# A change to a kernel

A Trainium2 kernel in raw Bass. Each change is traced through the code before it is run; then its result is given, and at the end why.

## The inputs

From the reference program:

~~~python
kernel_name = 'mk_dlrm_tower_d1_rec_r8_87b1d5'
~~~

The reference program's inputs, by name, type and shape:

~~~text
dense_ctx: float32 [512, 16]
ids: int32 [512, 40]
tbl_0: float32 [12500, 64]
tbl_1: float32 [1250, 64]
tbl_2: float32 [1000, 64]
tbl_3: float32 [1000, 64]
tbl_4: float32 [1250, 64]
tbl_5: float32 [1000, 64]
tbl_6: float32 [1000, 64]
tbl_7: float32 [12500, 64]
tbl_8: float32 [1000, 64]
tbl_9: float32 [125000, 64]
tbl_10: float32 [1250, 64]
tbl_11: float32 [1250, 64]
tbl_12: float32 [1000, 64]
tbl_13: float32 [1250, 64]
tbl_14: float32 [1250, 64]
tbl_15: float32 [125000, 64]
tbl_16: float32 [12500, 64]
tbl_17: float32 [12500, 64]
tbl_18: float32 [125000, 64]
tbl_19: float32 [12500, 64]
tbl_20: float32 [1000, 64]
tbl_21: float32 [1250, 64]
tbl_22: float32 [1250, 64]
tbl_23: float32 [1000, 64]
tbl_24: float32 [1250, 64]
tbl_25: float32 [1000, 64]
tbl_26: float32 [12500, 64]
tbl_27: float32 [1250, 64]
tbl_28: float32 [1000, 64]
tbl_29: float32 [12500, 64]
tbl_30: float32 [1250, 64]
tbl_31: float32 [1000, 64]
tbl_32: float32 [1250, 64]
tbl_33: float32 [1250, 64]
tbl_34: float32 [1000, 64]
tbl_35: float32 [1000, 64]
tbl_36: float32 [1000, 64]
tbl_37: float32 [1250, 64]
tbl_38: float32 [1250, 64]
tbl_39: float32 [1250, 64]
W_top1: float32 [796, 512]
b_top1: float32 [512]
W_top2: float32 [512, 256]
b_top2: float32 [256]
W_top3: float32 [256, 1]
L0_rec_W: float32 [780, 64, 64]
~~~

## The kernel

This version passes the check below.

~~~python
from contextlib import ExitStack
import numpy as np
import concourse.bass as bass
from concourse import mybir
F32 = mybir.dt.float32
I32 = mybir.dt.int32
ALU = mybir.AluOpType
ACT = mybir.ActivationFunctionType
P = 128
BATCH = 512
BT = BATCH // P
FIELDS = 40
DIM = 64
HALF = DIM // 2
DENSE = 16
PAIRS = FIELDS * (FIELDS - 1) // 2
KP = FIELDS // 2
QUADS = FIELDS // 4
H1, H2 = 512, 256
BLOCKS = 4
PER_CHUNK = 16
FETCHED_AT = (0, 16)
LOOKED_UP = 2
CODE_RING = 7
G_RING = 4
E_RING = 6
W_RING = 12
P_RING = 8
STEPS = 3
LAG = 7
AHEAD = 1
GATHER_LEAD = 12
PARAMS_AT = 12
def pair(i, j):
    return i * FIELDS - i * (i + 1) // 2 + j - i - 1
def plan_groups():
    groups = []
    for k in reversed(range(KP)):
        groups += [(k, M) for M in range(k // 2 + 1, QUADS)]
        if k % 2 == 0:
            groups.append((k, None))
    first = [(KP - 4, None), (KP - 2, None)]
    return first + [g for g in groups if g not in first]
GROUPS = plan_groups()
NG = len(GROUPS)
NU = NG // 2
CHUNKS = -(-NG // PER_CHUNK)
LAST_ROWS = 2 * (NG - PER_CHUNK * (CHUNKS - 1))
DENSE_AT = 32 * (BLOCKS - 1) + LAST_ROWS
ADDED = [n for n, (_, M) in enumerate(GROUPS) if M is not None and n >= 20 and n // 2 % 2 == 1]
def arrival(k):
    return KP - 1 - k
def pairs_of(n):
    k, M = GROUPS[n]
    return [[k, k], [k, k]] if M is not None else [[k + 1, k], [k, k]]
def first_group(u):
    return next((n for n, (k, _) in enumerate(GROUPS) if arrival(k) >= u), NG)
def last_group(u):
    return max(n for n in range(NG) for ks in pairs_of(n) for k in ks if arrival(k) == u)
SPLIT_FIRST = (0, 2, 3, 1)
FIRST = len(SPLIT_FIRST)
def place(u):
    return SPLIT_FIRST.index(u) if u < FIRST else u
def slot_of(k):
    return arrival(k) % E_RING
def order():
    u = 0
    for n in range(NG):
        while u < KP and first_group(u) - AHEAD <= n:
            yield "fields", u
            u += 1
        yield "group", n
def table_split(rows):
    used = max(d for d in range(1, P + 1) if rows % d == 0)
    return used, rows // used
def tower_kernel(nc, w_units, ids, ids_by_field, tables, dense, w1, b1, w2, b2, w3, out):
    with ExitStack() as ctx:
        def sb(name, shape, dt=F32):
            return ctx.enter_context(nc.sbuf_tensor(name, shape, dt))
        def ps(name, shape, dt=F32):
            return ctx.enter_context(nc.psum_tensor(name, shape, dt))
        def sem(name):
            return ctx.enter_context(nc.semaphore(name))
        ids_sb = sb("ids_sb", [P, FIELDS * BT], I32)
        ident = sb("ident", [P, P])
        looked_up = [2 * (KP - 1 - u) + f for u in range(LOOKED_UP) for f in range(2)]
        splits = {f: table_split(tables[f].shape[0]) for f in looked_up}
        first_row = sb("first_row", [P, len(looked_up)], I32)
        first_row_f = sb("first_row_f", [P, len(looked_up)])
        halves = sb("halves", [P, 62])
        quads = sb("quads", [P, 60])
        rows = sb("rows", [P, G_RING, BT, 2 * DIM])
        E = sb("E", [P, E_RING, BATCH])
        E4 = sb("E4", [P, QUADS, 2, BATCH])
        w_sb = sb("w_sb", [P, W_RING, BLOCKS * P])
        prod = sb("prod", [P, P_RING, 2, 2, BATCH])
        scratch = prod[:].rearrange("p a s b n -> p (a s b n)")
        small, at = {}, 0
        for f in looked_up:
            used, c = splits[f]
            small[f] = scratch[0:used, at:at + c * DIM].rearrange("p (c n) -> p c n", c=c)
            at += c * DIM
        ids_wide = scratch[:, at:at + len(looked_up) * BATCH].bitcast(I32).rearrange(
            "p (f n) -> p f n", f=len(looked_up))
        at += len(looked_up) * BATCH
        codes = scratch[:, at:at + CODE_RING * BATCH].rearrange(
            "p (c n) -> p c n", c=CODE_RING)
        z = sb("z", [P, CHUNKS, BATCH])
        w1_sb = sb("w1_sb", [P, CHUNKS, H1])
        w2_sb = sb("w2_sb", [P, H1 // P, H2])
        w3_sb = sb("w3_sb", [P, H2 // P])
        b1_sb = sb("b1_sb", [P, H1 // P])
        b2_sb = sb("b2_sb", [P, H2 // P])
        y_sb = sb("y_sb", [1, BATCH])
        h1 = E[:, 0:H1 // P, :]
        h2 = E[:, H1 // P:H1 // P + H2 // P, :]
        ps_t = ps("ps_t", [P, STEPS, 2, BATCH])
        ps_e = ps("ps_e", [P, BATCH])
        ps_z = ps("ps_z", [P, BATCH])
        free = [(2 * NG + s) % STEPS for s in range(STEPS)]
        h1_bank = [ps_e[:], ps_t[:, free[0], 0, :], ps_t[:, free[0], 1, :], ps_t[:, free[1], 0, :]]
        h2_bank = [ps_t[:, free[1], 1, :], ps_t[:, free[2], 0, :]]
        y_bank = ps_t[:, free[2], 1, :]
        e_bank = [ps_e[:], ps_t[:, STEPS - 1, 0, :], ps_t[:, STEPS - 1, 1, :]] + [ps_e[:]] * (KP - 3)
        ids_loaded = sem("ids_loaded")
        params_loaded = sem("params_loaded")
        wide_loaded = [sem(f"wide_loaded{u}") for u in range(LOOKED_UP)]
        small_loaded = {f: sem(f"small_loaded{f}") for f in looked_up}
        first_row_ready = sem("first_row_ready")
        first_row_cast = sem("first_row_cast")
        code_ready = sem("code_ready")
        code_used = sem("code_used")
        ident_zeroed = sem("ident_zeroed")
        ident_ready = sem("ident_ready")
        sums_zeroed = sem("sums_zeroed")
        sums_ready = sem("sums_ready")
        rows_loaded = [sem(f"rows_loaded{i}") for i in range(G_RING)]
        transposed = sem("transposed")
        e_copied = sem("e_copied")
        e4_placed = [sem(f"e4_placed{u}") for u in range(KP)]
        w_loaded = [sem(f"w_loaded{i}") for i in range(W_RING)]
        step_done = sem("step_done")
        product_ready = sem("product_ready")
        halves_added = sem("halves_added")
        two_reduced = sem("two_reduced")
        z_copied = sem("z_copied")
        z_tail_copied = sem("z_tail_copied")
        h1_summed = sem("h1_summed")
        h1_ready = sem("h1_ready")
        h2_summed = sem("h2_summed")
        h2_ready = sem("h2_ready")
        y_summed = sem("y_summed")
        y_ready = sem("y_ready")
        stored = sem("stored")
        code_list = [[(f, c) for c in range(max(splits[f][1] for f in looked_up[2 * u:2 * u + 2]))
                      for f in looked_up[2 * u:2 * u + 2] if c < splits[f][1]] for u in range(LOOKED_UP)]
        def wait_rows(eng, u):
            g = u - LOOKED_UP
            eng.wait_ge(rows_loaded[g % G_RING], 16 * 2 * BT * (g // G_RING + 1))
        block = ctx.enter_context(nc.Block())
        @block.sync
        def _(sp):
            sp.dma_start(ids_sb[:], ids).then_inc(ids_loaded, 16)
            for u in range(LOOKED_UP):
                sp.dma_start(ids_wide[:, 2 * u:2 * u + 2, :], ids_by_field[None, looked_up[2 * u]:looked_up[2 * u] + 2, :].
                             to_broadcast([P, 2, BATCH])).then_inc(wide_loaded[u], 16)
                for f in looked_up[2 * u:2 * u + 2]:
                    sp.dma_start(small[f], tables[f].rearrange("(p c) n -> p c n", p=splits[f][0])).then_inc(
                        small_loaded[f], 16)
            def load_params():
                for c in range(CHUNKS):
                    sp.dma_start(w1_sb[:, c, :], w1[c]).then_inc(params_loaded, 16)
                sp.dma_start(z[DENSE_AT:DENSE_AT + DENSE, CHUNKS - 1, :], dense).then_inc(params_loaded, 16)
                sp.dma_start(w2_sb[:], w2).then_inc(params_loaded, 16)
                sp.dma_start(w3_sb[:], w3).then_inc(params_loaded, 16)
                sp.dma_start(b1_sb[:], b1).then_inc(params_loaded, 16)
                sp.dma_start(b2_sb[:], b2).then_inc(params_loaded, 16)
            def load_weights(m):
                if m >= W_RING:
                    sp.wait_ge(step_done, 4 * (m - W_RING) + 4)
                sp.dma_start(w_sb[:, m % W_RING, :], w_units[m]).then_inc(w_loaded[m % W_RING], 16)
            for m in range(W_RING):
                load_weights(m)
            for kind, at in order():
                if kind == "fields":
                    if at == PARAMS_AT:
                        load_params()
                elif at % 2 == 1 and at // 2 + W_RING < NU:
                    load_weights(at // 2 + W_RING)
            sp.wait_ge(y_ready, 1)
            sp.dma_start(out, y_sb[:]).then_inc(stored, 16)
            sp.wait_ge(stored, 16)
        @block.gpsimd
        def _(pool):
            pool.memset(ident[:], 0.0).then_inc(ident_zeroed, 1)
            pool.wait_ge(ident_zeroed, 1)
            pool.affine_select(out=ident[:], in_=ident[:], compare_op=ALU.not_equal, fill=1.0, base=0,
                               pattern=[[-1, P]], channel_multiplier=1).then_inc(ident_ready, 1)
            for i, f in enumerate(looked_up):
                pool.iota(first_row[:, i:i + 1], pattern=[[0, 1]], base=0,
                          channel_multiplier=splits[f][1]).then_inc(first_row_ready, 1)
            pool.wait_ge(ids_loaded, 16)
            def gather(u):
                k = KP - 1 - u
                g = u - LOOKED_UP
                if g >= G_RING:
                    pool.wait_ge(transposed, g - G_RING + 1)
                for f in range(2):
                    for b in range(BT):
                        col = (2 * k + f) * BT + b
                        pool.indirect_dma_start(
                            rows[:, g % G_RING, b, f * DIM:(f + 1) * DIM], None, tables[2 * k + f],
                            bass.IndirectOffsetOnAxis(ap=ids_sb[:, col:col + 1], axis=0),
                        ).then_inc(rows_loaded[g % G_RING], 16)
            def add_halves(n):
                pool.wait_ge(product_ready, 2 * n + 2)
                pool.tensor_tensor(prod[:, n % P_RING, 0, :, :], prod[:, n % P_RING, 0, :, :],
                                   prod[:, n % P_RING, 1, :, :], ALU.add).then_inc(halves_added, 1)
            u = LOOKED_UP
            for n in range(NG):
                while u < KP and first_group(u) <= n + GATHER_LEAD:
                    gather(u)
                    u += 1
                if n in ADDED:
                    add_halves(n)
        @block.scalar
        def _(act):
            def copy_fields(u):
                k = KP - 1 - u
                if u < LOOKED_UP:
                    act.wait_ge(code_used, sum(len(codes_of) for codes_of in code_list[:u + 1]))
                else:
                    act.wait_ge(transposed, u - LOOKED_UP + 1)
                if u >= E_RING:
                    act.wait_ge(product_ready, 2 * last_group(u - E_RING) + 2)
                    act.wait_ge(e4_placed[u - E_RING], 64)
                act.activation(E[:, slot_of(k), :], e_bank[u], ACT.Copy).then_inc(e_copied, 1)
                if k < 2:
                    return
                act.wait_ge(e_copied, place(u) + 1)
                for f in range(2):
                    for h in range(2):
                        to, of = (2 * (k % 2) + f) * HALF, f * DIM + h * HALF
                        act.dma_start(E4[to:to + HALF, k // 2, h, :], E[of:of + HALF, slot_of(k), :]).then_inc(
                            e4_placed[u], 16)
            def copy_z(c):
                act.wait_ge(two_reduced, PER_CHUNK // 2 * (c + 1))
                act.activation(z[:, c, :], ps_z[:], ACT.Copy).then_inc(z_copied, 1)
            for u in SPLIT_FIRST:
                copy_fields(u)
            for kind, at in order():
                if kind == "fields":
                    if at >= FIRST:
                        copy_fields(at)
                elif at % 2 == 1 and at > LAG and (at - LAG + 2) % PER_CHUNK == 0:
                    copy_z((at - LAG) // PER_CHUNK)
            copy_z(CHUNKS - 2)
            act.wait_ge(two_reduced, NU)
            top = 32 * (BLOCKS - 1)
            act.activation(z[0:top, CHUNKS - 1, :], ps_z[0:top, :], ACT.Copy).then_inc(z_copied, 1)
            act.wait_ge(params_loaded, 16 * (CHUNKS + 5))
            for m in range(H1 // P):
                act.wait_ge(h1_summed, m + 1)
                act.activation(h1[:, m, :], h1_bank[m], ACT.Relu, bias=b1_sb[:, m:m + 1]).then_inc(h1_ready, 1)
            for m in range(H2 // P):
                act.wait_ge(h2_summed, m + 1)
                act.activation(h2[:, m, :], h2_bank[m], ACT.Relu, bias=b2_sb[:, m:m + 1]).then_inc(h2_ready, 1)
            act.wait_ge(y_summed, 1)
            act.activation(y_sb[:], y_bank[0:1, :], ACT.Copy).then_inc(y_ready, 1)
        @block.vector
        def _(dve):
            dve.memset(halves[:], 0.0).then_inc(sums_zeroed, 1)
            dve.memset(quads[:], 0.0).then_inc(sums_zeroed, 1)
            dve.wait_ge(sums_zeroed, 2)
            for h in range(2):
                dve.memset(halves[h * DIM:(h + 1) * DIM, 30 + h:31 + h], 1.0).then_inc(sums_ready, 1)
            for t in range(4):
                dve.memset(quads[t * HALF:(t + 1) * HALF, 28 + t:29 + t], 1.0).then_inc(sums_ready, 1)
            dve.wait_ge(first_row_ready, len(looked_up))
            dve.tensor_copy(first_row_f[:], first_row[:]).then_inc(first_row_cast, 1)
            dve.wait_ge(first_row_cast, 1)
            def encode(u):
                before = sum(len(codes_of) for codes_of in code_list[:u])
                dve.wait_ge(wide_loaded[u], 16)
                for j, (f, c) in enumerate(code_list[u], start=before):
                    if j >= CODE_RING:
                        dve.wait_ge(code_used, j - CODE_RING + 1)
                    used, i = splits[f][0], looked_up.index(f)
                    dve.tensor_scalar(codes[0:used, j % CODE_RING, :], ids_wide[0:used, i, :], float(c),
                                      first_row_f[0:used, i:i + 1], ALU.subtract, ALU.is_equal).then_inc(
                                          code_ready, 1)
            def multiply(n):
                k, M = GROUPS[n]
                if n >= P_RING:
                    dve.wait_ge(two_reduced, (n - P_RING) // 2 + 1)
                if M is None:
                    dve.wait_ge(e_copied, max(place(arrival(k)), place(arrival(k + 1))) + 1)
                elif k == 2 * M - 1:
                    for m in (2 * M, 2 * M + 1):
                        dve.wait_ge(e4_placed[arrival(m)], 64)
                for s in range(2):
                    if M is not None:
                        multiplier = E4[:, M, s, None, :].to_broadcast([P, 2, BATCH])
                    elif s == 0:
                        multiplier = E[:, slot_of(k + 1):slot_of(k + 1) + 2, :]
                    else:
                        multiplier = E[:, slot_of(k + 1), None, :].to_broadcast([P, 2, BATCH])
                    dve.wait_ge(step_done, 2 * n + s + 1)
                    dve.tensor_tensor(prod[:, n % P_RING, s, :, :], ps_t[:, (2 * n + s) % STEPS, :, :], multiplier,
                                      ALU.mult).then_inc(product_ready, 1)
            for u in range(LOOKED_UP):
                encode(u)
            for n in range(NG):
                multiply(n)
            dve.wait_ge(two_reduced, NU)
            top = 32 * (BLOCKS - 1)
            dve.tensor_copy(z[top:top + LAST_ROWS, CHUNKS - 1, :],
                            ps_z[top:top + LAST_ROWS, :]).then_inc(z_tail_copied, 1)
        @block.tensor
        def _(pe):
            def look_up_fields(u):
                before = sum(len(codes_of) for codes_of in code_list[:u])
                for j, (f, c) in enumerate(code_list[u], start=before):
                    if u == 1 and j - before in FETCHED_AT:
                        transpose_fields(LOOKED_UP + FETCHED_AT.index(j - before))
                    if c == 0:
                        pe.wait_ge(small_loaded[f], 16)
                    pe.wait_ge(code_ready, j + 1)
                    half = f % 2 * DIM
                    pe.matmul(e_bank[u][half:half + DIM, :], small[f][:, c, :],
                              codes[0:splits[f][0], j % CODE_RING, :],
                              start=(c == 0), stop=(c == splits[f][1] - 1)).then_inc(code_used, 1)
            def transpose_fields(u):
                wait_rows(pe, u)
                if u >= 3:
                    pe.wait_ge(e_copied, u if u > 3 else 1)
                for b in range(BT):
                    last = pe.transpose(e_bank[u][:, b * P:(b + 1) * P], rows[:, (u - LOOKED_UP) % G_RING, b, :],
                                        ident[:])
                last.then_inc(transposed, 1)
            def products(n):
                m = n // 2
                if n % 2 == 0:
                    pe.wait_ge(w_loaded[m % W_RING], 16 * (m // W_RING + 1))
                pe.wait_ge(e_copied, max(place(arrival(k)) for ks in pairs_of(n) for k in ks) + 1)
                for s in range(2):
                    step = 2 * n + s
                    if step == STEPS - 1:
                        pe.wait_ge(e_copied, FIRST)
                    if step >= STEPS:
                        pe.wait_ge(product_ready, step - STEPS + 1)
                    for j in range(2):
                        at, col = j * DIM, (n % 2 * 2 + s) * P
                        last = pe.matmul(ps_t[:, step % STEPS, j, :], w_sb[at:at + DIM, m % W_RING, col:col + P],
                                         E[at:at + DIM, slot_of(pairs_of(n)[s][j]), :], start=True, stop=True)
                    last.then_inc(step_done, 1)
            def reduce_two(n):
                c, q = divmod(n // 2, PER_CHUNK // 2)
                if c >= 1 and q == 0:
                    pe.wait_ge(z_copied, c)
                for g in (n, n + 1):
                    pe.wait_ge(product_ready, 2 * g + 2)
                    if g in ADDED:
                        pe.wait_ge(halves_added, ADDED.index(g) + 1)
                for s in range(2):
                    for g in (n, n + 1):
                        if s == 1 and g in ADDED:
                            continue
                        if GROUPS[g][1] is None:
                            ones = halves[:, 30 - 4 * q - 2 * s:62 - 4 * q - 2 * s]
                        else:
                            ones = quads[:, 28 - 4 * q:60 - 4 * q]
                        for j in range(2):
                            to = 32 * (2 * (g % 2) + j)
                            last = pe.matmul(ps_z[to:to + 32, :], ones, prod[:, g % P_RING, s, j, :],
                                             start=(q == 0 and s == 0),
                                             stop=((q == PER_CHUNK // 2 - 1 or n == NG - 2)
                                                   and (s == 1 or g in ADDED)))
                last.then_inc(two_reduced, 1)
            pe.wait_ge(ident_ready, 1)
            pe.wait_ge(sums_ready, 6)
            for u in range(LOOKED_UP):
                look_up_fields(u)
            for kind, at in order():
                if kind == "fields":
                    if at >= FIRST:
                        transpose_fields(at)
                else:
                    products(at)
                    if at >= LAG and at % 2 == 1:
                        reduce_two(at - LAG)
            def sum_h1(m, c0, c1):
                for c in range(c0, c1):
                    used = DENSE_AT + DENSE if c == CHUNKS - 1 else P
                    last = pe.matmul(h1_bank[m], w1_sb[0:used, c, m * P:(m + 1) * P], z[0:used, c, :],
                                     start=(c == 0), stop=(c == CHUNKS - 1))
                return last
            reduce_two(NG - 6)
            pe.wait_ge(params_loaded, 16 * (CHUNKS + 5))
            pe.wait_ge(z_copied, CHUNKS - 2)
            pe.wait_ge(e_copied, KP)
            sum_h1(0, 0, CHUNKS - 2)
            reduce_two(NG - 4)
            sum_h1(0, CHUNKS - 2, CHUNKS - 1)
            pe.wait_ge(product_ready, 2 * NG - 2)
            sum_h1(1, 0, CHUNKS - 1)
            reduce_two(NG - 2)
            for m in range(2, H1 // P):
                sum_h1(m, 0, CHUNKS - 1)
            pe.wait_ge(z_copied, CHUNKS)
            pe.wait_ge(z_tail_copied, 1)
            for m in range(H1 // P):
                sum_h1(m, CHUNKS - 1, CHUNKS).then_inc(h1_summed, 1)
            for c in range(H1 // P):
                pe.wait_ge(h1_ready, c + 1)
                for m in range(H2 // P):
                    last = pe.matmul(h2_bank[m], w2_sb[:, c, m * P:(m + 1) * P], h1[:, c, :],
                                     start=(c == 0), stop=(c == H1 // P - 1))
                    if c == H1 // P - 1:
                        last.then_inc(h2_summed, 1)
            for c in range(H2 // P):
                pe.wait_ge(h2_ready, c + 1)
                last = pe.matmul(y_bank[0:1, :], w3_sb[:, c:c + 1], h2[:, c, :],
                                 start=(c == 0), stop=(c == H2 // P - 1))
            last.then_inc(y_summed, 1)
def z_rows():
    at = np.full((CHUNKS, P), -1)
    for n, (k, M) in enumerate(GROUPS):
        for j in range(2):
            row = at[n // PER_CHUNK, 32 * (2 * (n % 2) + j) + 4 * (n // 2 % (PER_CHUNK // 2)):][:4]
            if M is not None:
                row[:] = [pair(2 * k + j, 4 * M + t) for t in range(4)]
            else:
                row[1 - j] = pair(2 * k + 2, 2 * k + 3) if j == 0 else pair(2 * k, 2 * k + 1)
                row[2:] = [pair(2 * k + j, 2 * k + 2), pair(2 * k + j, 2 * k + 3)]
    at[CHUNKS - 1, DENSE_AT:DENSE_AT + DENSE] = PAIRS + np.arange(DENSE)
    return at
def weight_index():
    d, e = np.arange(DIM)[:, None], np.arange(DIM)[None, :]
    at = np.full((NG, 2, 2, DIM, P), PAIRS * DIM * DIM)
    for n, (k, M) in enumerate(GROUPS):
        for j in range(2):
            if M is not None:
                for s in range(2):
                    for t in range(4):
                        at[n, s, j, :, t * HALF:(t + 1) * HALF] = (
                            pair(2 * k + j, 4 * M + t) * DIM * DIM + d * DIM + (e + s * HALF))[:, :HALF]
            else:
                for t in range(2):
                    at[n, 1, j, :, t * DIM:(t + 1) * DIM] = pair(2 * k + j, 2 * k + 2 + t) * DIM * DIM + d * DIM + e
        if M is None:
            at[n, 0, 0, :, DIM:] = pair(2 * k + 2, 2 * k + 3) * DIM * DIM + d * DIM + e
            at[n, 0, 1, :, :DIM] = pair(2 * k, 2 * k + 1) * DIM * DIM + e * DIM + d
    return at
def kernel(**inputs):
    from concourse import bacc
    from concourse.bass_utils import run_bass_kernel_spmd
    a = {k: np.asarray(v) for k, v in inputs.items()}
    f32 = a["L0_rec_W"].dtype
    w = np.concatenate([a["L0_rec_W"].reshape(-1), np.zeros(1, f32)])
    w_units = w[weight_index()].reshape(NU, 2, 2, 2, DIM, P).transpose(0, 3, 4, 1, 2, 5)
    w1 = np.concatenate([a["W_top1"], np.zeros((1, H1), f32)])[z_rows()]
    arrays = {
        "w_units": w_units.reshape(NU, P, BLOCKS * P),
        "ids_t": a["ids"].reshape(BT, P, FIELDS).transpose(1, 2, 0).reshape(P, FIELDS * BT),
        "ids_by_field": a["ids"].T,
        "dense_t": a["dense_ctx"].T,
        "w1": w1,
        "b1": a["b_top1"].reshape(H1 // P, P).T,
        "w2": a["W_top2"].reshape(H1 // P, P, H2).transpose(1, 0, 2),
        "b2": a["b_top2"].reshape(H2 // P, P).T,
        "w3": a["W_top3"].reshape(H2 // P, P).T,
    }
    for f in range(FIELDS):
        arrays[f"tbl_{f}"] = a[f"tbl_{f}"]
    arrays = {f"in_{k}": np.ascontiguousarray(v) for k, v in arrays.items()}
    nc = bacc.Bacc("TRN2", target_bir_lowering=False, num_devices=1)
    ap = {k: nc.dram_tensor(k, v.shape, mybir.dt.from_np(v.dtype), kind="ExternalInput").ap()
          for k, v in arrays.items()}
    out = nc.dram_tensor("out_y", (1, BATCH), F32, kind="ExternalOutput").ap()
    tower_kernel(nc, ap["in_w_units"], ap["in_ids_t"], ap["in_ids_by_field"], [ap[f"in_tbl_{f}"] for f in range(FIELDS)],
                 ap["in_dense_t"], ap["in_w1"], ap["in_b1"], ap["in_w2"], ap["in_b2"], ap["in_w3"], out)
    r = run_bass_kernel_spmd(nc, [arrays], core_ids=[0])
    return r.results[0]["out_y"].reshape(BATCH, 1)
~~~

## The check

Each version is built for the chip and then run in the instruction-level simulator with its race detector on. The run must end, and the outputs must be finite and agree with the reference within bounds. A version can fail by a data race, a semaphore race, a deadlock, NaN or inf, wrong values, a read of memory that it has not written, or a refusal by the build. The simulator fills memory that was never written with NaN and refuses most reads of bytes that still belong to an earlier tile. The race detector takes semaphore waits and drains, with what follows from them, as order. Queue order serves between TensorE's matmuls and transposes, except in the row-tile case below; on another engine it does not order a compute instruction's write after an earlier compute instruction's read, whatever the distance. It also counts as data races, when nothing orders them, two engines on one PSUM bank and 32-partition quadrant, reads included; two matmuls from different row tiles of one tiling mode into one bank and quadrant; and two Pool instructions in which different Q7 cores both read or both write the same 16 partitions, the cores being counted from each operand's start partition. A wait on an engine's compute instruction covers its earlier compute instructions. Most reads of SBUF or PSUM bytes last written under another tensor's name are refused, padding included.

## Change 1, to the kernel above

~~~diff
--- before.py
+++ after.py
@@ -24,30 +24,39 @@
 CODE_RING = 7
 G_RING = 4
 E_RING = 6
-W_RING = 12
+W_RING = 8
 P_RING = 8
+B_RING = 6
 STEPS = 3
 LAG = 7
-AHEAD = 1
 GATHER_LEAD = 12
 PARAMS_AT = 12
+WIDE = 8
+WIDE_K = KP - WIDE // 2
+BATCHED = (12, 10, 8, 7, 6, 5, 4, 3, 2, 1)
+BATCHED_FROM, BATCHED_EVERY = 7, (13, 3)
 def pair(i, j):
     return i * FIELDS - i * (i + 1) // 2 + j - i - 1
 def plan_groups():
     groups = []
     for k in reversed(range(KP)):
-        groups += [(k, M) for M in range(k // 2 + 1, QUADS)]
+        groups += [(k, M) for M in range(k // 2 + 1, QUADS - (WIDE // 4 if k in BATCHED else 0))]
         if k % 2 == 0:
             groups.append((k, None))
     first = [(KP - 4, None), (KP - 2, None)]
     return first + [g for g in groups if g not in first]
 GROUPS = plan_groups()
 NG = len(GROUPS)
-NU = NG // 2
-CHUNKS = -(-NG // PER_CHUNK)
-LAST_ROWS = 2 * (NG - PER_CHUNK * (CHUNKS - 1))
-DENSE_AT = 32 * (BLOCKS - 1) + LAST_ROWS
-ADDED = [n for n, (_, M) in enumerate(GROUPS) if M is not None and n >= 20 and n // 2 % 2 == 1]
+NC = NG // 2
+NB = len(BATCHED)
+NU = NC + NB
+CHUNKS = NG // PER_CHUNK
+B_PAIRS = 2 * WIDE * NB
+B_REST = B_PAIRS - P
+ALL_CHUNKS = CHUNKS + 2
+DENSE_AT = B_REST
+ADDED_COUPLES = (12, 13, 15, 18, 20, 21, 23, 25, 26, 27, 28, 30, 32, 33, 34, 35, 36, 37, 38)
+ADDED = [n for n in range(NG) if n // 2 in ADDED_COUPLES]
 def arrival(k):
     return KP - 1 - k
 def pairs_of(n):
@@ -55,21 +64,40 @@
     return [[k, k], [k, k]] if M is not None else [[k + 1, k], [k, k]]
 def first_group(u):
     return next((n for n, (k, _) in enumerate(GROUPS) if arrival(k) >= u), NG)
-def last_group(u):
-    return max(n for n in range(NG) for ks in pairs_of(n) for k in ks if arrival(k) == u)
+def ahead(u):
+    return 1 if u < 8 else 4
 SPLIT_FIRST = (0, 2, 3, 1)
 FIRST = len(SPLIT_FIRST)
+WIDE_AFTER = (1, 2)
 def place(u):
     return SPLIT_FIRST.index(u) if u < FIRST else u
 def slot_of(k):
     return arrival(k) % E_RING
 def order():
-    u = 0
+    u = j = units = 0
     for n in range(NG):
-        while u < KP and first_group(u) - AHEAD <= n:
+        while u < KP and first_group(u) - ahead(u) <= n:
             yield "fields", u
             u += 1
         yield "group", n
+        if n in WIDE_AFTER:
+            yield "rows", WIDE_AFTER.index(n)
+        units += n % 2
+        if n % 2 and j < NB and arrival(BATCHED[j]) < u and units >= (
+                BATCHED_FROM + BATCHED_EVERY[0] * j // BATCHED_EVERY[1]):
+            yield "batched", j
+            j += 1
+            units += 1
+UNITS = [(kind, at) for kind, at in order() if kind == "batched" or kind == "group" and at % 2 == 0]
+FIRST_STEP = {}
+for m, (kind, at) in enumerate(UNITS):
+    FIRST_STEP[kind, at] = BLOCKS * m
+    if kind == "group":
+        FIRST_STEP[kind, at + 1] = BLOCKS * m + 2
+def last_step(u):
+    k = KP - 1 - u
+    return max([FIRST_STEP["group", n] + 1 for n in range(NG) for ks in pairs_of(n) if k in ks]
+               + [FIRST_STEP["batched", j] + 3 for j in range(NB) if BATCHED[j] == k])
 def table_split(rows):
     used = max(d for d in range(1, P + 1) if rows % d == 0)
     return used, rows // used
@@ -90,10 +118,13 @@
         halves = sb("halves", [P, 62])
         quads = sb("quads", [P, 60])
         rows = sb("rows", [P, G_RING, BT, 2 * DIM])
+        wide_rows = sb("wide_rows", [P, BT, WIDE * DIM])
         E = sb("E", [P, E_RING, BATCH])
-        E4 = sb("E4", [P, QUADS, 2, BATCH])
+        E4 = sb("E4", [P, QUADS - 1, 2, BATCH])
         w_sb = sb("w_sb", [P, W_RING, BLOCKS * P])
         prod = sb("prod", [P, P_RING, 2, 2, BATCH])
+        batched = sb("batched", [P, B_RING, 2, WIDE, DIM])
+        zt = sb("zt", [P, BT, B_PAIRS])
         scratch = prod[:].rearrange("p a s b n -> p (a s b n)")
         small, at = {}, 0
         for f in looked_up:
@@ -105,8 +136,8 @@
         at += len(looked_up) * BATCH
         codes = scratch[:, at:at + CODE_RING * BATCH].rearrange(
             "p (c n) -> p c n", c=CODE_RING)
-        z = sb("z", [P, CHUNKS, BATCH])
-        w1_sb = sb("w1_sb", [P, CHUNKS, H1])
+        z = sb("z", [P, ALL_CHUNKS, BATCH])
+        w1_sb = sb("w1_sb", [P, ALL_CHUNKS, H1])
         w2_sb = sb("w2_sb", [P, H1 // P, H2])
         w3_sb = sb("w3_sb", [P, H2 // P])
         b1_sb = sb("b1_sb", [P, H1 // P])
@@ -117,10 +148,11 @@
         ps_t = ps("ps_t", [P, STEPS, 2, BATCH])
         ps_e = ps("ps_e", [P, BATCH])
         ps_z = ps("ps_z", [P, BATCH])
-        free = [(2 * NG + s) % STEPS for s in range(STEPS)]
+        free = [(BLOCKS * NU + s) % STEPS for s in range(STEPS)]
         h1_bank = [ps_e[:], ps_t[:, free[0], 0, :], ps_t[:, free[0], 1, :], ps_t[:, free[1], 0, :]]
         h2_bank = [ps_t[:, free[1], 1, :], ps_t[:, free[2], 0, :]]
         y_bank = ps_t[:, free[2], 1, :]
+        turn_bank = [ps_e[:], ps_t[:, free[2], 0, :]]
         e_bank = [ps_e[:], ps_t[:, STEPS - 1, 0, :], ps_t[:, STEPS - 1, 1, :]] + [ps_e[:]] * (KP - 3)
         ids_loaded = sem("ids_loaded")
         params_loaded = sem("params_loaded")
@@ -134,7 +166,10 @@
         ident_ready = sem("ident_ready")
         sums_zeroed = sem("sums_zeroed")
         sums_ready = sem("sums_ready")
+        wide_rows_loaded = [sem(f"wide_rows_loaded{u}") for u in range(LOOKED_UP, FIRST)]
         rows_loaded = [sem(f"rows_loaded{i}") for i in range(G_RING)]
+        rows_turned = sem("rows_turned")
+        rows_copied = sem("rows_copied")
         transposed = sem("transposed")
         e_copied = sem("e_copied")
         e4_placed = [sem(f"e4_placed{u}") for u in range(KP)]
@@ -144,7 +179,9 @@
         halves_added = sem("halves_added")
         two_reduced = sem("two_reduced")
         z_copied = sem("z_copied")
-        z_tail_copied = sem("z_tail_copied")
+        batched_summed = sem("batched_summed")
+        zt_turned = sem("zt_turned")
+        zt_copied = sem("zt_copied")
         h1_summed = sem("h1_summed")
         h1_ready = sem("h1_ready")
         h2_summed = sem("h2_summed")
@@ -154,9 +191,15 @@
         stored = sem("stored")
         code_list = [[(f, c) for c in range(max(splits[f][1] for f in looked_up[2 * u:2 * u + 2]))
                       for f in looked_up[2 * u:2 * u + 2] if c < splits[f][1]] for u in range(LOOKED_UP)]
+        def rows_of(u, b):
+            if u < FIRST:
+                at = (KP - 1 - u - WIDE_K) * 2 * DIM
+                return wide_rows[:, b, at:at + 2 * DIM]
+            return rows[:, (u - FIRST) % G_RING, b, :]
+        def rows_semaphore(u):
+            return wide_rows_loaded[u - LOOKED_UP] if u < FIRST else rows_loaded[(u - FIRST) % G_RING]
         def wait_rows(eng, u):
-            g = u - LOOKED_UP
-            eng.wait_ge(rows_loaded[g % G_RING], 16 * 2 * BT * (g // G_RING + 1))
+            eng.wait_ge(rows_semaphore(u), 16 * 2 * BT * (1 if u < FIRST else (u - FIRST) // G_RING + 1))
         block = ctx.enter_context(nc.Block())
         @block.sync
         def _(sp):
@@ -168,25 +211,24 @@
                     sp.dma_start(small[f], tables[f].rearrange("(p c) n -> p c n", p=splits[f][0])).then_inc(
                         small_loaded[f], 16)
             def load_params():
-                for c in range(CHUNKS):
+                for c in range(ALL_CHUNKS):
                     sp.dma_start(w1_sb[:, c, :], w1[c]).then_inc(params_loaded, 16)
-                sp.dma_start(z[DENSE_AT:DENSE_AT + DENSE, CHUNKS - 1, :], dense).then_inc(params_loaded, 16)
+                sp.dma_start(z[DENSE_AT:DENSE_AT + DENSE, ALL_CHUNKS - 1, :], dense).then_inc(params_loaded, 16)
                 sp.dma_start(w2_sb[:], w2).then_inc(params_loaded, 16)
                 sp.dma_start(w3_sb[:], w3).then_inc(params_loaded, 16)
                 sp.dma_start(b1_sb[:], b1).then_inc(params_loaded, 16)
                 sp.dma_start(b2_sb[:], b2).then_inc(params_loaded, 16)
             def load_weights(m):
                 if m >= W_RING:
-                    sp.wait_ge(step_done, 4 * (m - W_RING) + 4)
+                    sp.wait_ge(step_done, BLOCKS * (m - W_RING + 1))
                 sp.dma_start(w_sb[:, m % W_RING, :], w_units[m]).then_inc(w_loaded[m % W_RING], 16)
             for m in range(W_RING):
                 load_weights(m)
             for kind, at in order():
-                if kind == "fields":
-                    if at == PARAMS_AT:
-                        load_params()
-                elif at % 2 == 1 and at // 2 + W_RING < NU:
-                    load_weights(at // 2 + W_RING)
+                if kind == "fields" and at == PARAMS_AT:
+                    load_params()
+                elif (kind, at) in UNITS and UNITS.index((kind, at)) + W_RING < NU:
+                    load_weights(UNITS.index((kind, at)) + W_RING)
             sp.wait_ge(y_ready, 1)
             sp.dma_start(out, y_sb[:]).then_inc(stored, 16)
             sp.wait_ge(stored, 16)
@@ -202,18 +244,17 @@
             pool.wait_ge(ids_loaded, 16)
             def gather(u):
                 k = KP - 1 - u
-                g = u - LOOKED_UP
-                if g >= G_RING:
-                    pool.wait_ge(transposed, g - G_RING + 1)
+                if u >= FIRST + G_RING:
+                    pool.wait_ge(transposed, u - G_RING - LOOKED_UP + 1)
                 for f in range(2):
                     for b in range(BT):
                         col = (2 * k + f) * BT + b
                         pool.indirect_dma_start(
-                            rows[:, g % G_RING, b, f * DIM:(f + 1) * DIM], None, tables[2 * k + f],
+                            rows_of(u, b)[:, f * DIM:(f + 1) * DIM], None, tables[2 * k + f],
                             bass.IndirectOffsetOnAxis(ap=ids_sb[:, col:col + 1], axis=0),
-                        ).then_inc(rows_loaded[g % G_RING], 16)
+                        ).then_inc(rows_semaphore(u), 16)
             def add_halves(n):
-                pool.wait_ge(product_ready, 2 * n + 2)
+                pool.wait_ge(product_ready, FIRST_STEP["group", n] + 2)
                 pool.tensor_tensor(prod[:, n % P_RING, 0, :, :], prod[:, n % P_RING, 0, :, :],
                                    prod[:, n % P_RING, 1, :, :], ALU.add).then_inc(halves_added, 1)
             u = LOOKED_UP
@@ -232,7 +273,7 @@
                 else:
                     act.wait_ge(transposed, u - LOOKED_UP + 1)
                 if u >= E_RING:
-                    act.wait_ge(product_ready, 2 * last_group(u - E_RING) + 2)
+                    act.wait_ge(product_ready, last_step(u - E_RING) + 1)
                     act.wait_ge(e4_placed[u - E_RING], 64)
                 act.activation(E[:, slot_of(k), :], e_bank[u], ACT.Copy).then_inc(e_copied, 1)
                 if k < 2:
@@ -241,24 +282,41 @@
                 for f in range(2):
                     for h in range(2):
                         to, of = (2 * (k % 2) + f) * HALF, f * DIM + h * HALF
-                        act.dma_start(E4[to:to + HALF, k // 2, h, :], E[of:of + HALF, slot_of(k), :]).then_inc(
+                        act.dma_start(E4[to:to + HALF, k // 2 - 1, h, :], E[of:of + HALF, slot_of(k), :]).then_inc(
                             e4_placed[u], 16)
-            def copy_z(c):
-                act.wait_ge(two_reduced, PER_CHUNK // 2 * (c + 1))
-                act.activation(z[:, c, :], ps_z[:], ACT.Copy).then_inc(z_copied, 1)
+            def copy_rows(u):
+                at = (KP - 1 - u - WIDE_K) * 2 * DIM
+                act.wait_ge(rows_turned, u + 1)
+                act.activation(wide_rows[:, :, at:at + 2 * DIM], ps_e[:].rearrange("p (b n) -> p b n", b=BT),
+                               ACT.Copy).then_inc(rows_copied, 1)
+            def sum_batched(j, b):
+                act.wait_ge(product_ready, FIRST_STEP["batched", j] + b + 1)
+                for i in range(2):
+                    for f in range(WIDE):
+                        at = (2 * j + i) * WIDE + f
+                        products = batched[:, (BT * j + b) % B_RING, i, f, :]
+                        last = act.activation(products, products, ACT.Copy, accum_out=zt[:, b, at:at + 1])
+                last.then_inc(batched_summed, 1)
             for u in SPLIT_FIRST:
                 copy_fields(u)
+            left = []
             for kind, at in order():
-                if kind == "fields":
-                    if at >= FIRST:
-                        copy_fields(at)
-                elif at % 2 == 1 and at > LAG and (at - LAG + 2) % PER_CHUNK == 0:
-                    copy_z((at - LAG) // PER_CHUNK)
-            copy_z(CHUNKS - 2)
-            act.wait_ge(two_reduced, NU)
-            top = 32 * (BLOCKS - 1)
-            act.activation(z[0:top, CHUNKS - 1, :], ps_z[0:top, :], ACT.Copy).then_inc(z_copied, 1)
-            act.wait_ge(params_loaded, 16 * (CHUNKS + 5))
+                if kind == "fields" and at >= FIRST:
+                    copy_fields(at)
+                elif kind == "rows":
+                    copy_rows(at)
+                elif kind == "batched":
+                    left += [(at, b) for b in range(BT)]
+                elif kind == "group" and left and at % 7 in (0, 2, 3, 5):
+                    sum_batched(*left.pop(0))
+            assert len(left) <= (B_REST // (2 * WIDE)) * BT
+            act.wait_ge(zt_turned, 1)
+            act.activation(z[:, CHUNKS, :], turn_bank[0], ACT.Copy).then_inc(zt_copied, 1)
+            for j, b in left:
+                sum_batched(j, b)
+            act.wait_ge(zt_turned, 2)
+            act.activation(z[0:B_REST, CHUNKS + 1, :], turn_bank[1][0:B_REST, :], ACT.Copy).then_inc(zt_copied, 1)
+            act.wait_ge(params_loaded, 16 * (ALL_CHUNKS + 5))
             for m in range(H1 // P):
                 act.wait_ge(h1_summed, m + 1)
                 act.activation(h1[:, m, :], h1_bank[m], ACT.Relu, bias=b1_sb[:, m:m + 1]).then_inc(h1_ready, 1)
@@ -300,22 +358,41 @@
                         dve.wait_ge(e4_placed[arrival(m)], 64)
                 for s in range(2):
                     if M is not None:
-                        multiplier = E4[:, M, s, None, :].to_broadcast([P, 2, BATCH])
+                        multiplier = E4[:, M - 1, s, None, :].to_broadcast([P, 2, BATCH])
                     elif s == 0:
                         multiplier = E[:, slot_of(k + 1):slot_of(k + 1) + 2, :]
                     else:
                         multiplier = E[:, slot_of(k + 1), None, :].to_broadcast([P, 2, BATCH])
-                    dve.wait_ge(step_done, 2 * n + s + 1)
-                    dve.tensor_tensor(prod[:, n % P_RING, s, :, :], ps_t[:, (2 * n + s) % STEPS, :, :], multiplier,
+                    step = FIRST_STEP["group", n] + s
+                    dve.wait_ge(step_done, step + 1)
+                    dve.tensor_tensor(prod[:, n % P_RING, s, :, :], ps_t[:, step % STEPS, :, :], multiplier,
                                       ALU.mult).then_inc(product_ready, 1)
             for u in range(LOOKED_UP):
                 encode(u)
-            for n in range(NG):
-                multiply(n)
-            dve.wait_ge(two_reduced, NU)
-            top = 32 * (BLOCKS - 1)
-            dve.tensor_copy(z[top:top + LAST_ROWS, CHUNKS - 1, :],
-                            ps_z[top:top + LAST_ROWS, :]).then_inc(z_tail_copied, 1)
+            def multiply_batched(j):
+                if j == 0:
+                    dve.wait_ge(e_copied, FIRST)
+                    dve.wait_ge(rows_copied, LOOKED_UP)
+                for b in range(BT):
+                    at, step = BT * j + b, FIRST_STEP["batched", j] + b
+                    if at >= B_RING:
+                        dve.wait_ge(batched_summed, at - B_RING + 1)
+                    dve.wait_ge(step_done, step + 1)
+                    dve.tensor_tensor(batched[:, at % B_RING, :, :, :].rearrange("p i f n -> p i (f n)"),
+                                      ps_t[:, step % STEPS, :, :],
+                                      wide_rows[:, b, None, :].to_broadcast([P, 2, WIDE * DIM]),
+                                      ALU.mult).then_inc(product_ready, 1)
+            def copy_z(c):
+                dve.wait_ge(two_reduced, PER_CHUNK // 2 * (c + 1))
+                dve.tensor_copy(z[:, c, :], ps_z[:]).then_inc(z_copied, 1)
+            for kind, at in order():
+                if kind == "batched":
+                    multiply_batched(at)
+                elif kind == "group":
+                    multiply(at)
+                    if at > LAG and at % 2 == 1 and (at - LAG + 2) % PER_CHUNK == 0:
+                        copy_z((at - LAG) // PER_CHUNK)
+            copy_z(CHUNKS - 1)
         @block.tensor
         def _(pe):
             def look_up_fields(u):
@@ -334,17 +411,37 @@
                 wait_rows(pe, u)
                 if u >= 3:
                     pe.wait_ge(e_copied, u if u > 3 else 1)
+                if u == FIRST:
+                    pe.wait_ge(rows_copied, LOOKED_UP)
                 for b in range(BT):
-                    last = pe.transpose(e_bank[u][:, b * P:(b + 1) * P], rows[:, (u - LOOKED_UP) % G_RING, b, :],
-                                        ident[:])
+                    last = pe.transpose(e_bank[u][:, b * P:(b + 1) * P], rows_of(u, b), ident[:])
                 last.then_inc(transposed, 1)
+            def turn_rows(u):
+                pe.wait_ge(e_copied, FIRST)
+                if u > 0:
+                    pe.wait_ge(rows_copied, u)
+                for b in range(BT):
+                    last = pe.transpose(ps_e[:, b * P:(b + 1) * P], E[:, u, b * P:(b + 1) * P], ident[:])
+                last.then_inc(rows_turned, 1)
+            def batched_products(j):
+                k, m = BATCHED[j], UNITS.index(("batched", j))
+                pe.wait_ge(w_loaded[m % W_RING], 16 * (m // W_RING + 1))
+                pe.wait_ge(e_copied, place(arrival(k)) + 1)
+                for b in range(BT):
+                    step = BLOCKS * m + b
+                    pe.wait_ge(product_ready, step - STEPS + 1)
+                    for i in range(2):
+                        at = i * DIM
+                        last = pe.matmul(ps_t[:, step % STEPS, i, :], E[at:at + DIM, slot_of(k), b * P:(b + 1) * P],
+                                         w_sb[at:at + DIM, m % W_RING, :], start=True, stop=True)
+                    last.then_inc(step_done, 1)
             def products(n):
-                m = n // 2
+                m = FIRST_STEP["group", n] // BLOCKS
                 if n % 2 == 0:
                     pe.wait_ge(w_loaded[m % W_RING], 16 * (m // W_RING + 1))
                 pe.wait_ge(e_copied, max(place(arrival(k)) for ks in pairs_of(n) for k in ks) + 1)
                 for s in range(2):
-                    step = 2 * n + s
+                    step = FIRST_STEP["group", n] + s
                     if step == STEPS - 1:
                         pe.wait_ge(e_copied, FIRST)
                     if step >= STEPS:
@@ -359,7 +456,7 @@
                 if c >= 1 and q == 0:
                     pe.wait_ge(z_copied, c)
                 for g in (n, n + 1):
-                    pe.wait_ge(product_ready, 2 * g + 2)
+                    pe.wait_ge(product_ready, FIRST_STEP["group", g] + 2)
                     if g in ADDED:
                         pe.wait_ge(halves_added, ADDED.index(g) + 1)
                 for s in range(2):
@@ -374,8 +471,7 @@
                             to = 32 * (2 * (g % 2) + j)
                             last = pe.matmul(ps_z[to:to + 32, :], ones, prod[:, g % P_RING, s, j, :],
                                              start=(q == 0 and s == 0),
-                                             stop=((q == PER_CHUNK // 2 - 1 or n == NG - 2)
-                                                   and (s == 1 or g in ADDED)))
+                                             stop=(q == PER_CHUNK // 2 - 1 and (s == 1 or g in ADDED)))
                 last.then_inc(two_reduced, 1)
             pe.wait_ge(ident_ready, 1)
             pe.wait_ge(sums_ready, 6)
@@ -385,32 +481,47 @@
                 if kind == "fields":
                     if at >= FIRST:
                         transpose_fields(at)
+                elif kind == "rows":
+                    turn_rows(at)
+                elif kind == "batched":
+                    batched_products(at)
                 else:
                     products(at)
                     if at >= LAG and at % 2 == 1:
                         reduce_two(at - LAG)
-            def sum_h1(m, c0, c1):
-                for c in range(c0, c1):
-                    used = DENSE_AT + DENSE if c == CHUNKS - 1 else P
+            def sum_h1(m, chunks):
+                for c in chunks:
+                    used = DENSE_AT + DENSE if c == ALL_CHUNKS - 1 else P
                     last = pe.matmul(h1_bank[m], w1_sb[0:used, c, m * P:(m + 1) * P], z[0:used, c, :],
-                                     start=(c == 0), stop=(c == CHUNKS - 1))
+                                     start=(c == 0), stop=(c == ALL_CHUNKS - 1))
                 return last
+            def turn_zt(i):
+                used = B_REST if i else P
+                for b in range(BT):
+                    last = pe.transpose(turn_bank[i][0:used, b * P:(b + 1) * P], zt[:, b, i * P:i * P + used], ident[:])
+                last.then_inc(zt_turned, 1)
             reduce_two(NG - 6)
-            pe.wait_ge(params_loaded, 16 * (CHUNKS + 5))
-            pe.wait_ge(z_copied, CHUNKS - 2)
             pe.wait_ge(e_copied, KP)
-            sum_h1(0, 0, CHUNKS - 2)
+            pe.wait_ge(batched_summed, BT * (P // (2 * WIDE)))
+            turn_zt(0)
             reduce_two(NG - 4)
-            sum_h1(0, CHUNKS - 2, CHUNKS - 1)
-            pe.wait_ge(product_ready, 2 * NG - 2)
-            sum_h1(1, 0, CHUNKS - 1)
+            pe.wait_ge(params_loaded, 16 * (ALL_CHUNKS + 5))
+            pe.wait_ge(z_copied, CHUNKS - 1)
+            pe.wait_ge(product_ready, BLOCKS * NU - 2)
+            for m in (1, 2):
+                sum_h1(m, range(CHUNKS - 1))
             reduce_two(NG - 2)
-            for m in range(2, H1 // P):
-                sum_h1(m, 0, CHUNKS - 1)
+            sum_h1(3, range(CHUNKS - 1))
+            pe.wait_ge(zt_copied, 1)
+            sum_h1(0, range(CHUNKS - 1))
             pe.wait_ge(z_copied, CHUNKS)
-            pe.wait_ge(z_tail_copied, 1)
             for m in range(H1 // P):
-                sum_h1(m, CHUNKS - 1, CHUNKS).then_inc(h1_summed, 1)
+                sum_h1(m, range(CHUNKS - 1, CHUNKS + 1))
+            pe.wait_ge(batched_summed, BT * NB)
+            turn_zt(1)
+            pe.wait_ge(zt_copied, 2)
+            for m in range(H1 // P):
+                sum_h1(m, range(CHUNKS + 1, ALL_CHUNKS)).then_inc(h1_summed, 1)
             for c in range(H1 // P):
                 pe.wait_ge(h1_ready, c + 1)
                 for m in range(H2 // P):
@@ -424,7 +535,7 @@
                                  start=(c == 0), stop=(c == H2 // P - 1))
             last.then_inc(y_summed, 1)
 def z_rows():
-    at = np.full((CHUNKS, P), -1)
+    at = np.full((ALL_CHUNKS, P), -1)
     for n, (k, M) in enumerate(GROUPS):
         for j in range(2):
             row = at[n // PER_CHUNK, 32 * (2 * (n % 2) + j) + 4 * (n // 2 % (PER_CHUNK // 2)):][:4]
@@ -433,24 +544,35 @@
             else:
                 row[1 - j] = pair(2 * k + 2, 2 * k + 3) if j == 0 else pair(2 * k, 2 * k + 1)
                 row[2:] = [pair(2 * k + j, 2 * k + 2), pair(2 * k + j, 2 * k + 3)]
-    at[CHUNKS - 1, DENSE_AT:DENSE_AT + DENSE] = PAIRS + np.arange(DENSE)
+    at[CHUNKS:].reshape(-1)[:B_PAIRS] = [pair(2 * k + i, FIELDS - WIDE + f)
+                                         for k in BATCHED for i in range(2) for f in range(WIDE)]
+    at[ALL_CHUNKS - 1, DENSE_AT:DENSE_AT + DENSE] = PAIRS + np.arange(DENSE)
     return at
 def weight_index():
     d, e = np.arange(DIM)[:, None], np.arange(DIM)[None, :]
-    at = np.full((NG, 2, 2, DIM, P), PAIRS * DIM * DIM)
-    for n, (k, M) in enumerate(GROUPS):
+    at = np.full((NU, 2, DIM, BLOCKS * P), PAIRS * DIM * DIM)
+    for m, (kind, first) in enumerate(UNITS):
         for j in range(2):
-            if M is not None:
-                for s in range(2):
-                    for t in range(4):
-                        at[n, s, j, :, t * HALF:(t + 1) * HALF] = (
-                            pair(2 * k + j, 4 * M + t) * DIM * DIM + d * DIM + (e + s * HALF))[:, :HALF]
-            else:
+            if kind == "batched":
+                for f in range(WIDE):
+                    at[m, j, :, f * DIM:(f + 1) * DIM] = (
+                        pair(2 * BATCHED[first] + j, FIELDS - WIDE + f) * DIM * DIM + d * DIM + e)
+                continue
+            for n in (first, first + 1):
+                k, M = GROUPS[n]
+                step = [at[m, j, :, (n % 2 * 2 + s) * P:][:, :P] for s in range(2)]
+                if M is not None:
+                    for s in range(2):
+                        for t in range(4):
+                            step[s][:, t * HALF:(t + 1) * HALF] = (
+                                pair(2 * k + j, 4 * M + t) * DIM * DIM + d * DIM + (e + s * HALF))[:, :HALF]
+                    continue
                 for t in range(2):
-                    at[n, 1, j, :, t * DIM:(t + 1) * DIM] = pair(2 * k + j, 2 * k + 2 + t) * DIM * DIM + d * DIM + e
-        if M is None:
-            at[n, 0, 0, :, DIM:] = pair(2 * k + 2, 2 * k + 3) * DIM * DIM + d * DIM + e
-            at[n, 0, 1, :, :DIM] = pair(2 * k, 2 * k + 1) * DIM * DIM + e * DIM + d
+                    step[1][:, t * DIM:(t + 1) * DIM] = pair(2 * k + j, 2 * k + 2 + t) * DIM * DIM + d * DIM + e
+                if j == 0:
+                    step[0][:, DIM:] = pair(2 * k + 2, 2 * k + 3) * DIM * DIM + d * DIM + e
+                else:
+                    step[0][:, :DIM] = pair(2 * k, 2 * k + 1) * DIM * DIM + e * DIM + d
     return at
 def kernel(**inputs):
     from concourse import bacc
@@ -458,7 +580,7 @@
     a = {k: np.asarray(v) for k, v in inputs.items()}
     f32 = a["L0_rec_W"].dtype
     w = np.concatenate([a["L0_rec_W"].reshape(-1), np.zeros(1, f32)])
-    w_units = w[weight_index()].reshape(NU, 2, 2, 2, DIM, P).transpose(0, 3, 4, 1, 2, 5)
+    w_units = w[weight_index()]
     w1 = np.concatenate([a["W_top1"], np.zeros((1, H1), f32)])[z_rows()]
     arrays = {
         "w_units": w_units.reshape(NU, P, BLOCKS * P),
~~~

### Trace

1. The hunks in order.
- Constants: `W_RING` 12→8, new `B_RING`, `WIDE`, `BATCHED`, `ahead`, a hand-written `ADDED_COUPLES`, and a new `order()` yielding "rows" and "batched".
- `UNITS`, `FIRST_STEP` and `last_step` renumber the steps.
- SBUF: new `wide_rows`, `batched`, `zt`; `E4` loses a quad; `z` and `w1_sb` use `ALL_CHUNKS`.
- PSUM: `free` recomputed; `turn_bank` on `ps_e` and a `ps_t` bank.
- Semaphores: `wide_rows_loaded`, `rows_turned`, `rows_copied`, `batched_summed`, `zt_turned`, `zt_copied`; `z_tail_copied` is removed.
- SP loads by unit. Pool gathers fields 2 and 3 into `wide_rows`.
- ACT gains `copy_rows` and `sum_batched`; `copy_z` moves to DVE, which also gains `multiply_batched`.
- PE gains `turn_rows`, `batched_products`, `turn_zt` and a reordered tail.
- Host: `z_rows` and `weight_index` rebuilt.

2. Sizes. Without batching there are 90 quad groups and 10 None groups; each of ten batched k drops two, so `NG`=80, `NC`=40, `NU`=50, `CHUNKS`=5, `B_PAIRS`=160, `B_REST`=32, `ALL_CHUNKS`=7, `DENSE_AT`=32. Chunk 6 has 48 live rows.

3. Does SBUF still fit? Bytes per partition: ids 640, ident 512, first rows 32, halves and quads 488, rows 8192, wide_rows 8192, E 12288, E4 36864, w_sb 16384, prod 65536, batched 24576, zt 2560, z 14336, w1 14336, w2 4096, w3 and biases 32, y 2048. The sum is 211112. The Trainium skill (SBUF) puts the usable size at about 208 KiB, 212992. Rounding small tensors to 32 bytes adds about 120, so roughly 1.7 KB is left. It fits.

4. `order()` by hand. None groups are n=0,1,8,13,20,29,38,49,62,79. Fields 4..19 come before n=3,5,8,11,11,14,17,22,26,30,35,40,46,52,59,66. Rows 0 and 1 follow groups 1 and 2. Batched 0 needs `units`≥7, reached at n=13, with u=9 > arrival 7. The rest follow n=19,25,33,39,45,53,59,65,73, and each arrival test holds (last: 18<20). All ten are emitted, at unit indices 7,11,15,20,24,28,33,37,41,46. A batched unit always follows an odd n, so group pairs stay whole and `FIRST_STEP` counts 200 steps. PE and DVE both walk `order()`, so `product_ready` equals step+1.

5. Could Pool halve-add a None group, whose halves must not merge? None couples are 0,4,6,10,14,24,31,39; `ADDED_COUPLES` contains none of them. Closed.

6. Rows path. `turn_rows(0)` waits `e_copied` 4, so both uses of `ps_e` (fields 0 and 3) are drained. It reads E slot 0, and `copy_rows` writes columns 384..511, fields 38 and 39. `turn_rows(1)` waits `rows_copied` 1 and fills 256..383. Gathers for k=17 and 16 fill 128..255 and 0..127. Does transpose 4 overwrite `ps_e` early? It comes after rows 1 and has `if u == FIRST: pe.wait_ge(rows_copied, LOOKED_UP)`. ACT cannot overwrite E slots 0 and 1 at fields 6 and 7 before PE's read, having already waited `rows_turned` 1 and 2.

7. Are all of `wide_rows` ordered before DVE's first read? DVE waits `e_copied` 4 and `rows_copied` 2. The gather bytes follow the chain `wide_rows_loaded`→`transposed`→`e_copied`. Nothing rewrites them. Closed.

8. Gather ring. Field 8 reuses slot 0 of `rows` and waits `transposed` 8-4-2+1=3; fields 2, 3, 4 give 1, 2, 3. Correct. Semaphore targets are 128 per round, from eight DMAs.

9. Batched multiply. The stationary operand is `E[at:at+DIM, slot, 128]` and the moving one is `[64,512]`, both on the same 64 rows. Output i=0 and i=1 go to different banks, so the two row tiles never share a bank. The wait `step - STEPS + 1` frees the bank. DVE multiplies one PSUM operand by one SBUF operand, shapes `[128,2,512]`, a legal pair.

10. E slot lifetime. Field 13 overwrites k=12 and waits `last_step(7)+1`, which includes batched 0 (steps 28..31, issued before fields 13). Field 19 needs k=6: groups 34..38 and batched 4 after n=39, while fields 19 comes at n=66. Field 18 needs k=7 through group 38. No cycle.

11. Can ACT's summing lag and lock DVE? `batched` has six slots, so batched j needs 4j-2 sums. Pops occur at n=14,16,17,19,21,23,24,26,28,30 and so on. By n=25 there are 7 (needs 6), by 45, 19 (18), by 65, 30 (30), by 73, 35 (34). ACT reaches each count before a later `copy_fields` could block on PE. After n=79 two remain, (9,2) and (9,3); the assert allows 8.

12. `sum_batched` copies in place over identical addresses and writes a separate `zt` column per call. The Trainium skill (ScalarE) gives ACTIVATE an accumulator output adding results along the free dimension. DVE reuses slot `at % 6` only after `batched_summed` at-5, which covers at-6. The increment on the sixteenth activation covers the earlier fifteen.

13. `copy_z` on DVE follows groups 21,37,53,69. At 21 it waits `two_reduced` 8, and PE issues `reduce_two(14)` inside group 21 with its products ready. PE's next chunk waits `z_copied` c. `multiply(79)` needs `two_reduced` 36, issued at n=77. No cycle. Each couple covers all four 32-partition strips, so whole-bank reads of `ps_z` are initialised.

14. Weights. SP loads unit i+8 after `step_done` 4(i+1). `w_loaded` targets match m//8+1. Host columns f*64+e match `wide_rows`; for ordinary groups (n%2*2+s)*128 reproduces the old transpose.

15. `E4` index. Writes use `k // 2 - 1` for k≥2, reads `M - 1`, M from 1 to 9: slots 0..8. First use of each M is odd k=2M-1; batched odd k is 7,5,3,1, whose M of 4..1 survives, so the `e4_placed` wait remains.

16. Tail. 200%3=2, so `free`=[2,0,1]. `turn_zt(0)` waits `e_copied` 20 and `batched_summed` 32, exactly jobs 0..7, filling `zt` columns 0..127. `sum_h1(1)` and `(2)` use stage 2, last step 197; `product_ready` 198 covers it. `reduce_two(78)` waits 200, freeing stage 0 for `sum_h1(3)`. `sum_h1(0)` waits `zt_copied` 1 before taking `ps_e`. Chunk 4 waits `z_copied` 5.

17. `turn_zt(1)` writes 32 partitions of `ps_t[:,1,0]`, whose last product was step 199, after `batched_summed` 40. ACT copies only those rows, and `zt_copied` 2 precedes both chunk 6 and the later `h2_bank[1]` use. Can ACT and PE wait on each other? ACT needs `zt_turned` 1 before its last two sums; PE gives it on 32, without those. Closed. Chunk 6 reads rows 0..47: 32 from ACT, 16 from the dense DMA; `params_loaded` 192 is twelve DMAs. K=48 matmuls all start at row 0.

18. Host rows: `at[CHUNKS:].reshape(-1)[:160]` is a view, in order (j,i,f), matching `(2*j+i)*WIDE+f`. h1 and h2 over E follow all E4 DMAs through DVE waits.

19. Forecast: no fault found. The riskiest new access is the reuse of `batched` under the interleaved ACT schedule, closed by `dve.wait_ge(batched_summed, at - B_RING + 1)` with the counts in step 11. Residual doubt is the narrow SBUF margin and the accumulator output's handling.

Verdict before the run: it passes the check (chance of passing: 85 in 100).

### Result

The version passed the check. It also gave the right result on a Trainium2 chip.

## Why change 1 passed

A near version read memory that it had not written, or went out of bounds:

~~~text
RuntimeError: Attempt to read data for sbuf tensor z (id: 20) accessed memory that's partially uninitialized
~~~

From that version to this one:

~~~diff
--- before.py
+++ after.py
@@ -55,5 +55,5 @@
 B_REST = B_PAIRS - P
 ALL_CHUNKS = CHUNKS + 2
-DENSE_AT = 64
+DENSE_AT = B_REST
 ADDED_COUPLES = (12, 13, 15, 18, 20, 21, 23, 25, 26, 27, 28, 30, 32, 33, 34, 35, 36, 37, 38)
 ADDED = [n for n in range(NG) if n // 2 in ADDED_COUPLES]
~~~

The place most easily broken is the last chunk of `z`, which has two writers. ACT copies `z[0:B_REST, CHUNKS + 1, :]`, rows 0 to 31, since `B_REST` is 160-128=32. SP's DMA fills `z[DENSE_AT:DENSE_AT + DENSE, ALL_CHUNKS - 1, :]`. The final `sum_h1` reads `z[0:used, c, :]` with `used = DENSE_AT + DENSE`. `DENSE_AT = B_REST` makes the writers meet: rows 0 to 31 and 32 to 47, with the read ending at 48. PE waits for both, through `params_loaded` and `zt_copied` 2.

With `DENSE_AT = 64` the dense rows are 64 to 79 and the matmul reads 80 rows. No instruction writes rows 32 to 63 of that chunk, and nothing clears `z`. That matches "sbuf tensor z" and "partially uninitialized". The message names no instruction; the reader is likely the chunk-6 matmul. The zero rows that `z_rows` gives `w1` there would not excuse the read.

The deciding rule, that never-written memory may as a rule not be read, comes from the check's text and the message. Elsewhere, `batched` slots are reused only after `dve.wait_ge(batched_summed, at - B_RING + 1)`, and each `turn_bank` is drained before reuse.

The trace in hindsight. Step 17 closed the risk that the near version exposes: "Chunk 6 reads rows 0..47: 32 from ACT, 16 from the dense DMA". Step 19 ranked `batched` reuse higher; step 11's counts (7, 19, 30, 35 sums against 6, 18, 30, 34) recount correctly.

Step 5 is false in "couples are 0,4,6,10,14,24,31,39": group 38 is also a None group, so couple 19 belongs in the list. `ADDED_COUPLES` lacks 19 too, so its conclusion stands.

In step 17 the stage-1 bank is freed by `reduce_two(NG - 2)`'s wait for `product_ready` 200; `batched_summed` 40 alone does not reach step 199.

The pass settles the doubts about the SBUF margin (211112 bytes recounted) and the accumulator output; the chip run gave the right result as well.

To carry over. When a change gives a buffer's last chunk new writers and a new row offset, check that the written row ranges cover, without a gap, every row that the matmul reads, including rows whose weights are zero.
